# A change to a kernel

A Trainium2 kernel in Tile. Each change is traced through the code before it is run; then its result is given, and at the end why.

## The reference

~~~python
import numpy as np
import jax
import jax.numpy as jnp
def _softmax(x, axis=-1):
    return jax.nn.softmax(x, axis=axis)
def _gelu(x):
    return jax.nn.gelu(x, approximate=True)
def _silu(x):
    return jax.nn.silu(x)
def _sigmoid(x):
    return jax.nn.sigmoid(x)
def _layernorm(x, axis=-1, eps=1e-05):
    m = jnp.mean(x, axis=axis, keepdims=True)
    v = jnp.var(x, axis=axis, keepdims=True)
    return (x - m) / jnp.sqrt(v + eps)
def _scatter_add(tgt, idx, src, axis=0):
    return tgt.at[idx].add(src)
def _segment_sum(src, seg, n):
    return jax.ops.segment_sum(src, seg, n)
kernel_name = 'mk_adaln_d1_jaxref_r4_bd6188'
def setup_inputs(seed: int=0):
    np.random.seed(seed)
    _w = jnp.asarray
    def _L0_attn_setup():
        import jax, jax.numpy as jnp
        import numpy as np
        D_MODEL = 256
        N_HEADS = 16
        SEQ_LEN = 512
        BATCH = 4
        D_HEAD = D_MODEL // N_HEADS
        key = jax.random.key(seed)
        ks = jax.random.split(key, 5)
        s = 1.0 / np.sqrt(D_MODEL)
        x = jax.random.normal(ks[0], (BATCH, SEQ_LEN, D_MODEL), dtype=jnp.float32)
        W_qkv = jax.random.uniform(ks[1], (3 * D_MODEL, D_MODEL), jnp.float32, -s, s)
        b_qkv = jax.random.uniform(ks[2], (3 * D_MODEL,), jnp.float32, -s, s)
        W_o = jax.random.uniform(ks[3], (D_MODEL, D_MODEL), jnp.float32, -s, s)
        b_o = jax.random.uniform(ks[4], (D_MODEL,), jnp.float32, -s, s)
        return {'x': x, 'W_qkv': W_qkv, 'b_qkv': b_qkv, 'W_o': W_o, 'b_o': b_o}
    _L0_attn_in = _L0_attn_setup()
    def _L0_ffn_setup():
        import jax, jax.numpy as jnp
        import numpy as np
        D_MODEL, D_FF, N_EXPERTS, TOP_K = (256, 512, 8, 2)
        B, S = (2, 512)
        key = jax.random.key(seed)
        k1, k2, k3, k4 = jax.random.split(key, 4)
        scale = 0.02
        return {'x': jax.random.normal(k1, (B, S, D_MODEL), dtype=jnp.float32), 'gate_w': jax.random.normal(k2, (D_MODEL, N_EXPERTS), dtype=jnp.float32) * scale, 'w1': jax.random.normal(k3, (N_EXPERTS, D_MODEL, D_FF), dtype=jnp.float32) * scale, 'w2': jax.random.normal(k4, (N_EXPERTS, D_FF, D_MODEL), dtype=jnp.float32) * scale}
    _L0_ffn_in = _L0_ffn_setup()
    _L0_c = _w((lambda *s: np.random.randn(*s).astype(np.float32) * 0.05)(4, 256))
    _L0_wmod = _w((lambda *s: np.random.randn(*s).astype(np.float32) * 0.05)(256, 6 * 256) * 256 ** (-0.5))
    _d = {'L0_attn_x': _L0_attn_in['x'], 'L0_attn_W_qkv': _L0_attn_in['W_qkv'], 'L0_attn_b_qkv': _L0_attn_in['b_qkv'], 'L0_attn_W_o': _L0_attn_in['W_o'], 'L0_attn_b_o': _L0_attn_in['b_o'], 'L0_ffn_gate_w': _L0_ffn_in['gate_w'], 'L0_ffn_w1': _L0_ffn_in['w1'], 'L0_ffn_w2': _L0_ffn_in['w2'], 'L0_c': _L0_c, 'L0_wmod': _L0_wmod}
    _x0 = _d['L0_attn_x']
    _d['L0_attn_x'] = jax.random.normal(jax.random.fold_in(jax.random.key(seed), 1), (4, 1024, 256), dtype=_x0.dtype)
    del _x0
    return _d
def reference(L0_attn_x, L0_attn_W_qkv, L0_attn_b_qkv, L0_attn_W_o, L0_attn_b_o, L0_ffn_gate_w, L0_ffn_w1, L0_ffn_w2, L0_c, L0_wmod):
    def _L0_attn_ref(x, W_qkv, b_qkv, W_o, b_o):
        import jax, jax.numpy as jnp
        import numpy as np
        D_MODEL = 256
        N_HEADS = 16
        SEQ_LEN = 512
        BATCH = 4
        D_HEAD = D_MODEL // N_HEADS
        b, t, d = x.shape
        qkv = x @ W_qkv.T + b_qkv
        qkv = qkv.reshape(b, t, 3, N_HEADS, D_HEAD)
        Q, K, V = jnp.moveaxis(qkv, 2, 0)
        Q = Q.transpose(0, 2, 1, 3)
        K = K.transpose(0, 2, 1, 3)
        V = V.transpose(0, 2, 1, 3)
        scores = jnp.einsum('bhqd,bhkd->bhqk', Q, K) / np.sqrt(D_HEAD)
        causal = jnp.triu(jnp.full((t, t), -jnp.inf, dtype=scores.dtype), k=1)
        attn = jax.nn.softmax(scores + causal, axis=-1)
        O = jnp.einsum('bhqk,bhkd->bhqd', attn, V)
        O = O.transpose(0, 2, 1, 3).reshape(b, t, d)
        return O @ W_o.T + b_o
    def _L0_ffn_ref(x, gate_w, w1, w2):
        import jax, jax.numpy as jnp
        import numpy as np
        D_MODEL, D_FF, N_EXPERTS, TOP_K = (256, 512, 8, 2)
        B, S = (2, 512)
        router_logits = jnp.einsum('bsd,de->bse', x, gate_w)
        top_logits, top_idx = jax.lax.top_k(router_logits, TOP_K)
        top_w = jax.nn.softmax(top_logits, axis=-1)
        combine = jnp.sum(jax.nn.one_hot(top_idx, N_EXPERTS, dtype=x.dtype) * top_w[..., None], axis=-2)
        h = jax.nn.silu(jnp.einsum('bsd,edf->ebsf', x, w1))
        y = jnp.einsum('ebsf,efd->ebsd', h, w2)
        out = jnp.einsum('ebsd,bse->bsd', y, combine)
        return out
    x = L0_attn_x
    mod = (_silu(L0_c) @ L0_wmod).reshape(L0_c.shape[0], 6, 1, -1)
    sa, ca, ga, sb, cb, gb = (mod[:, 0], mod[:, 1], mod[:, 2], mod[:, 3], mod[:, 4], mod[:, 5])
    ga = (2 * (ga >= 0) - 1) * jnp.maximum(jnp.abs(ga), 0.25)
    gb = (2 * (gb >= 0) - 1) * jnp.maximum(jnp.abs(gb), 0.25)
    h = _layernorm(x, axis=-1) * (1 + ca) + sa
    x = x + ga * _L0_attn_ref(h, L0_attn_W_qkv, L0_attn_b_qkv, L0_attn_W_o, L0_attn_b_o)
    h = _layernorm(x, axis=-1) * (1 + cb) + sb
    x = x + gb * _L0_ffn_ref(h, L0_ffn_gate_w, L0_ffn_w1, L0_ffn_w2)
    return x
_drawn_inputs = setup_inputs
def setup_inputs(seed=0):
    import zlib
    import numpy as np
    out = dict(_drawn_inputs(seed))
    spreads = {}
    factors = {'L0_attn_W_qkv': 7.467,
     'L0_attn_b_qkv': 8.0,
     'L0_attn_W_o': 5.903,
     'L0_attn_b_o': 21.513,
     'L0_ffn_gate_w': 4.912,
     'L0_ffn_w1': 4.274,
     'L0_ffn_w2': 4.233,
     'L0_c': 3.062,
     'L0_wmod': 3.011}
    for name, (base, spread) in spreads.items():
        noise = np.random.default_rng([zlib.crc32(name.encode()), seed]).standard_normal(out[name].shape)
        drawn = base * np.exp(spread * noise) if base else spread * noise
        out[name] = jnp.asarray(drawn.astype(out[name].dtype))
    for name, factor in factors.items():
        out[name] = (out[name] * factor).astype(out[name].dtype)
    return out
~~~

## The kernel

This version passes the check below. Parts that the changes do not touch are left out, as marked.

~~~python
from collections import deque
from contextlib import ExitStack
import concourse.bass as bass
import concourse.tile as tile
from concourse import mybir
from concourse.masks import make_identity
from concourse._compat import with_exitstack
F32 = mybir.dt.float32
I32 = mybir.dt.int32
AF = mybir.ActivationFunctionType
ALU = mybir.AluOpType
AX = mybir.AxisListType
PSUM = bass.MemoryType.PSUM
DRAM = bass.MemoryType.DRAM
P = 128
D = 256
NDC = D // P
H = 16
DH = D // H
HW = 32
NQD = H * HW // P
E = 8
FF = 512
NFC = FF // P
BLK = 256
FW = 8
RW = D + 2
EPS = 1e-5
MASKED = -3.0e38
SCALE = 1.0 / DH**0.5
def layer_norm_stats(nc, pool, x_b, eps, tag):
    nt = x_b.shape[1]
    mv = pool.tile([P, nt, 2], F32, tag=f"mv{tag}", name=f"mv{tag}")
    for t in range(nt):
        st = pool.tile([P, 6], F32, tag=f"st{tag}", name=f"st{tag}")
        nc.vector.bn_stats(st, x_b[:, t, :])
        nc.vector.bn_aggr(mv[:, t, :], st)
    ve = pool.tile([P, nt], F32, tag=f"ve{tag}", name=f"ve{tag}")
    nc.vector.tensor_scalar(ve, mv[:, :, 1], EPS, None, ALU.add)
    rs = pool.tile([P, nt], F32, tag=f"rs{tag}", name=f"rs{tag}")
    nc.scalar.activation(rs, mv[:, :, 1], AF.Sqrt, bias=eps)
    nc.vector.reciprocal(rs, rs)
    nw = pool.tile([P, nt], F32, tag=f"nw{tag}", name=f"nw{tag}")
    nc.vector.tensor_tensor(nw, rs, rs, ALU.mult)
    nc.vector.tensor_tensor(nw, nw, ve, ALU.mult)
    nc.vector.tensor_scalar(nw, nw, -0.5, 1.5, ALU.mult, ALU.add)
    nc.vector.tensor_tensor(rs, rs, nw, ALU.mult)
    return mv, rs
def normalized(nc, pool, x_b, mv, rs, half, tag):
    xn = pool.tile([P, 4, D], F32, tag=f"xn{tag}", name=f"xn{tag}")
    for i in range(4):
        t = 4 * half + i
        nc.vector.tensor_scalar(
            xn[:, i, :], x_b[:, t, :], mv[:, t, 0:1], rs[:, t : t + 1], ALU.subtract, ALU.mult
        )
    return xn
def transposed(nc, ps, xn, dc, ident, out, scale, bias):
    for i in range(4):
        nc.tensor.transpose(ps[:, i * P : (i + 1) * P], xn[:, i, dc * P : (dc + 1) * P], ident)
    nc.scalar.activation(out, ps, AF.Identity, bias=bias, scale=scale)
@with_exitstack
def adaln_block_kernel(
# ... lines 63 to 78 left out
):
    nc = tc.nc
    B, T, _ = x.shape
    NT = T // P
    NH = T // 512
    NTOK = B * T
    NB = (2 * NTOK - E) // BLK + E
    JUNK = E * NTOK
    const = ctx.enter_context(tc.tile_pool(name="const", bufs=1))
    xpool = ctx.enter_context(tc.tile_pool(name="xpool", bufs=1))
    dram = ctx.enter_context(tc.tile_pool(name="dram", bufs=1, space=DRAM))
    slots = dram.tile([JUNK + BLK, RW], F32, name="slots")
    results = dram.tile([2 * NTOK, D], F32, name="results")
    def ctile(shape, name, dtype=F32):
        return const.tile(shape, dtype, tag=name, name=name)
    xs = [xpool.tile([P, NT, D], F32, tag=f"x{b}", name=f"x{b}") for b in range(B)]
# ... lines 95 to 100 left out
    extra = ctile([P, 1], "extra")
    nc.gpsimd.memset(extra, 0.0)
    for j in range(4):
        nc.gpsimd.affine_select(
            out=extra, in_=extra, compare_op=ALU.not_equal, fill=-1.0, base=-HW * j - DH,
            pattern=[[0, 1]], channel_multiplier=1,
        )
    cmask = ctile([P, 512], "cmask")
    nc.gpsimd.memset(cmask, 0.0)
    nc.gpsimd.affine_select(
        out=cmask[:, 512 - P : 512], in_=cmask[:, 512 - P : 512], compare_op=ALU.is_ge, fill=MASKED,
        base=0, pattern=[[-1, P]], channel_multiplier=1,
    )
    lower, upto = ctile([P, E, E], "lower"), ctile([P, E, E], "upto")
    for mask, op in ((lower, ALU.is_gt), (upto, ALU.is_ge)):
        nc.gpsimd.memset(mask, 1.0)
        nc.gpsimd.affine_select(
            out=mask, in_=mask, compare_op=op, fill=0.0, base=0,
            pattern=[[1, E], [-1, E]], channel_multiplier=0,
        )
    before, ones = ctile([P, P], "before"), ctile([P, P], "ones")
    nc.gpsimd.memset(ones, 1.0)
    nc.gpsimd.memset(before, 1.0)
    nc.gpsimd.affine_select(
        out=before, in_=before, compare_op=ALU.is_gt, fill=0.0, base=0,
        pattern=[[1, P]], channel_multiplier=-1,
    )
    def counted(pattern, name, base=0, channel=0):
        shape = [P, *(n for _, n in pattern)]
        i = ctile(shape, name + "_i", I32)
        nc.gpsimd.iota(i, pattern=pattern, base=base, channel_multiplier=channel)
        f = ctile(shape, name)
        nc.gpsimd.tensor_copy(f, i)
        return i, f
    goes = [counted([[P, B * NT]], f"goes{k}", k * NTOK, 1)[0] for k in range(2)]
# ... lines 136 to 139 left out
    cumt = ctile([P, NT + 1, E], "cumt")
    nc.gpsimd.memset(cumt, 0.0)
    eps = ctile([P, 1], "eps")
    nc.gpsimd.memset(eps, EPS)
    gates = ctile([P, B, 2, D], "gates")
    mods2 = ctile([P, B, 2, D], "mods2")
# ... lines 146 to 150 left out
    with tc.tile_pool(name="setup", bufs=1) as sp, tc.tile_pool(name="setup2", bufs=2) as sp2, tc.tile_pool(
        name="setup_ps", bufs=2, space=PSUM
    ) as sps:
        sc = sp.tile([P, NDC, B], F32, name="sc")
        nc.scalar.dma_start(out=sc, in_=cT.rearrange("(c p) b -> p c b", p=P))
        wm = sp.tile([P, NDC, 6 * D], F32, name="wm")
        nc.scalar.dma_start(out=wm, in_=wmod.rearrange("(c p) n -> p c n", p=P))
        for w, w_s in ((wq, wq_s), (wk, wk_s)):
            padded = sp2.tile([P, NDC, H, HW], F32, name="padded")
            nc.sync.dma_start(out=padded, in_=w.rearrange("(c p) (h w) -> p c h w", p=P, w=HW))
            nc.gpsimd.tensor_copy(w_s.rearrange("p c (h d) -> p c h d", d=DH), padded[:, :, :, 0:DH])
        nc.scalar.activation(sc, sc, AF.Silu)
        ps_m = sps.tile([P, 12, B], F32, name="ps_m")
        for n in range(12):
            for dc in range(NDC):
                nc.tensor.matmul(
                    ps_m[:, n, :], wm[:, dc, n * P : (n + 1) * P], sc[:, dc, :],
                    start=(dc == 0), stop=(dc == NDC - 1),
                )
        nc.vector.tensor_copy(modT, ps_m)
        nc.vector.tensor_scalar(scale1[:, 0:2, :], modT[:, 2:4, :], 1.0, None, ALU.add)
        scb = sp.tile([P, NDC, B, P], F32, name="scb")
        nc.vector.tensor_copy(scb, sc.unsqueeze(3).to_broadcast([P, NDC, B, P]))
        for b in range(B):
            ps_g = sps.tile([P, 2, D], F32, name="ps_g")
            for i, j in enumerate((2, 5)):
                for dc in range(NDC):
                    nc.tensor.matmul(
# ... lines 179 to 181 left out
            g = sp2.tile([P, 2, D], F32, name="g")
            nc.scalar.copy(g, ps_g)
            sg = sp2.tile([P, 2, D], F32, name="sg")
            nc.vector.tensor_scalar(sg, g, 0.0, 2.0, ALU.is_ge, ALU.mult)
            nc.vector.scalar_tensor_tensor(g, g, -1.0, g, ALU.mult, ALU.max)
            nc.vector.tensor_scalar(g, g, 0.25, None, ALU.max)
            nc.vector.scalar_tensor_tensor(gates[:, b, :, :], sg, -1.0, g, ALU.add, ALU.mult)
            ps_g = sps.tile([P, 2, D], F32, name="ps_g")
            for i, j in enumerate((4, 3)):
                for dc in range(NDC):
                    nc.tensor.matmul(
                        ps_g[:, i, :], scb[:, dc, b, :], wm[:, dc, j * D : (j + 1) * D],
                        start=(dc == 0), stop=(dc == NDC - 1),
                    )
            nc.vector.tensor_scalar(mods2[:, b, 0, :], ps_g[:, 0, :], 1.0, None, ALU.add)
            nc.scalar.copy(mods2[:, b, 1, :], ps_g[:, 1, :])
    blank = dram.tile([P * FW, RW], F32, name="blank")
    with tc.tile_pool(name="fill", bufs=1) as fp:
        fill = fp.tile([P, FW, RW], F32, name="fill")
        nc.gpsimd.memset(fill, 0.0)
        nc.gpsimd.iota(
            fill[:, :, D].bitcast(I32), pattern=[[0, FW]], base=2 * NTOK, channel_multiplier=0
        )
        nc.scalar.dma_start(out=blank.rearrange("(p j) d -> p j d", j=FW), in_=fill)
    FILLS = list(range(0, JUNK + BLK, P * FW))
    def fill_slots(r):
        n = min(P * FW, JUNK + BLK - r)
        nc.sync.dma_start(
            out=slots[r : r + n, :].rearrange("(p j) d -> p j d", j=FW),
            in_=blank[0:n, :].rearrange("(p j) d -> p j d", j=FW),
        )
    with ExitStack() as actx:
        def pool(name, bufs, **kw):
            return actx.enter_context(tc.tile_pool(name=name, bufs=bufs, **kw))
        apool = pool("apool", 1)
        ocp = pool("ocp", 2)
        nrm = pool("nrm", 2)
        wgp = pool("wgp", 1)
        small = pool("small", 3)
        xnp = pool("xnp", 1)
        htp = pool("htp", 1)
        qkc = pool("qkc", 2)
        pp = pool("pp", 6)
        mxp = pool("mxp", 3)
        dnp = actx.enter_context(tc.tile_pool(name="dnp", bufs=3, space=DRAM))
        ps_sc = pool("ps_sc", 1, space=PSUM)
        ps_av = pool("ps_av", 1, space=PSUM)
        def atile(shape, name):
            return apool.tile(shape, F32, tag=name, name=name)
        def load(ap_in, shape, name, eng=nc.sync):
            t = atile(shape, name)
            eng.dma_start(out=t, in_=ap_in)
            return t
        bq_s, bk_s = atile([P, 2], "bq_s"), atile([P, 2], "bk_s")
        for src, dst in ((bq, bq_s), (bk, bk_s)):
            for a in range(2):
                for j in range(4):
                    r = 64 * a + DH * j
                    nc.scalar.dma_start(out=dst[r : r + DH, :], in_=src[HW * j : HW * j + DH, a : NQD : 2])
        nc.vector.tensor_scalar(bq_s, bq_s, SCALE, None, ALU.mult)
        wv_s = load(wv.rearrange("(c p) n -> p c n", p=P), [P, NDC, D], "wv_s")
        bv_s = load(bv.partition_broadcast(P), [P, D], "bv_s", nc.scalar)
        for b in range(1, B):
            nc.sync.dma_start(out=xs[b], in_=x_view[b])
        wo_s = atile([P, 2, D], "wo_s")
        for h in range(H):
            r = DH * (h % 8)
            nc.sync.dma_start(out=wo_s[r : r + DH, h // 8, :], in_=wo[HW * h : HW * h + DH, :])
        bo_s = load(wo[DH : DH + 1, :].to_broadcast([P, D]), [P, D], "bo_s")
        nc.sync.dma_start(out=gw, in_=gate_w.rearrange("(c p) e -> p c e", p=P))
        vaug = [atile([P, NT, H, HW], f"vaug{i}") for i in range(2)]
        for v in vaug:
            nc.gpsimd.memset(v[:, :, :, DH:HW], 1.0)
        qTs = [atile([P, T], f"qT{i}") for i in range(3)]
        kTs = [atile([P, T], f"kT{i}") for i in range(3)]
        for i in range(3):
            nc.gpsimd.memset(qTs[i], 0.0)
            nc.scalar.copy(kTs[i], extra.to_broadcast([P, T]))
        unused = atile([P, 512], "unused")
        zrows = dnp.tile([4, T], F32, tag="zrows", name="zrows")
        nc.sync.dma_start(out=zrows, in_=qTs[0][0:4, :])
        st = {}
        RING = 7
        ring = ps_sc.tile([P, RING, 512], F32, tag="ring", name="ring")
        taken = 0
        def banks(n):
            nonlocal taken
            taken += n
            return [i % RING for i in range(taken - n, taken)]
        def runs(two):
            k, l = two
            if l == k + 1:
                return [(0, 2, ring[:, k : k + 2, :])]
            return [(0, 1, ring[:, k : k + 1, :]), (1, 1, ring[:, l : l + 1, :])]
        def misc():
            return ring[:, banks(1)[0], :]
        def ln_pieces(b):
            def begin():
                st["ln", b] = layer_norm_stats(nc, small, xs[b], eps, "a")
                st["hT", b] = htp.tile([P, NDC, T], F32, tag="hT", name="hT")
            def piece(half, dc):
                def run():
                    if dc == 0:
                        st["xn", b] = normalized(nc, xnp, xs[b], *st["ln", b], half, "a")
                    transposed(
                        nc, misc(), st["xn", b], dc, ident,
                        st["hT", b][:, dc, half * 512 : (half + 1) * 512],
                        scale1[:, dc, b : b + 1], modT[:, dc, b : b + 1],
                    )
                return run
            return [begin] + [piece(h, dc) for h in range(NH) for dc in range(NDC)]
        def v_pieces(b):
            def piece(t):
                def run():
                    ps = misc()
                    for dc in range(NDC):
                        nc.tensor.matmul(
                            ps[:, 0:D], st["hT", b][:, dc, t * P : (t + 1) * P], wv_s[:, dc, :],
                            start=(dc == 0), stop=(dc == NDC - 1),
                        )
                    nc.vector.tensor_tensor(
                        vaug[b % 2][:, t, :, 0:DH],
                        ps[:, 0:D].rearrange("p (h d) -> p h d", d=DH),
                        bv_s.rearrange("p (h d) -> p h d", d=DH),
                        ALU.add,
                    )
                return run
            return [piece(t) for t in range(NT)]
        def qk_pieces(b, c):
            def piece(which, half):
                def run():
                    if half == 0:
                        st[which, b, c] = qkc.tile([P, T], F32, tag=which, name=which)
                    w = wq_s if which == "qc" else wk_s
                    cols = slice(half * 512, (half + 1) * 512)
                    ps = misc()
                    for dc in range(NDC):
                        nc.tensor.matmul(
                            ps, w[:, dc, c * P : (c + 1) * P], st["hT", b][:, dc, cols],
                            start=(dc == 0), stop=(dc == NDC - 1),
                        )
                    bias, scale = (bq_s, SCALE) if which == "qc" else (bk_s, 1.0)
                    nc.scalar.activation(
                        st[which, b, c][:, cols], ps, AF.Identity, bias=bias[:, c : c + 1], scale=scale
                    )
                return run
            return [piece(w, half) for half in range(NH) for w in ("qc", "kc")]
        def spread(u):
            def run():
                b, qd = divmod(u, NQD)
                nc.sync.dma_start(out=qTs[u % 3][DH : P : HW, :], in_=zrows)
                for src, dst in ((st["qc", b, qd // 2], qTs[u % 3]), (st["kc", b, qd // 2], kTs[u % 3])):
                    for j in range(4):
                        r = 64 * (qd % 2) + DH * j
                        nc.sync.dma_start(out=dst[HW * j : HW * j + DH, :], in_=src[r : r + DH, :])
            return run
        m_steps = (
            [(3 - i, 0) for i in range(4)] + [(4 + i, 0) for i in range(4)] + [(7 - i, 1) for i in range(4)]
        )
        def m_matmul(u, i, j, k):
            qt, kb = m_steps[i]
            r = HW * j
            n = (qt % 4 + 1) * P if kb == qt // 4 else 512
            nc.tensor.matmul(
                ring[:, k, 0:n], qTs[u % 3][r : r + HW, qt * P : (qt + 1) * P],
                kTs[u % 3][r : r + HW, kb * 512 : kb * 512 + n], start=True, stop=True,
            )
        def m_read(u, i, pr, two):
            qt, kb = m_steps[i]
            half = qt // 4
            n = (qt % 4 + 1) * P
            if ("mx", u, half) not in st:
                st["mx", u, half] = mxp.tile([P, 4, 4], F32, tag="mx", name="mx")
            if half and ("mf", u) not in st:
                st["mf", u] = mxp.tile([P, 4, 4], F32, tag="mf", name="mf")
            if kb < half:
                for f, w, ps in runs(two):
                    nc.vector.tensor_reduce(
                        st["mf", u][:, 2 * pr + f : 2 * pr + f + w, qt - 4], ps, AX.X, ALU.max
                    )
                return
            for f, k in enumerate(two):
                j = 2 * pr + f
                nc.vector.tensor_tensor_reduce(
                    out=unused[:, 0:n], in0=ring[:, k, 0:n], in1=cmask[:, 512 - n : 512], scale=1.0,
                    scalar=st["mf", u][:, j, qt - 4 : qt - 3] if kb else MASKED, op0=ALU.add, op1=ALU.max,
                    accum_out=st["mx", u, half][:, j, qt % 4 : qt % 4 + 1],
                )
        def max_rows(u, half):
            def run():
                ps = misc()[0:16, 0:P]
                nc.tensor.transpose(ps, st["mx", u, half].rearrange("p j i -> p (j i)"), ident)
                rows = mxp.tile([16, P], F32, tag="rows", name="rows")
                nc.scalar.copy(rows, ps)
                nc.sync.dma_start(
                    out=qTs[u % 3][DH : P : HW, half * 512 : (half + 1) * 512], in_=rows
                )
            return run
        s_steps = [(qb, kt) for qb in range(NH) for kt in range(4 * qb + 4)]
        def s_matmul(u, i, j, k):
            qb, kt = s_steps[i]
            r0 = max(0, kt - 4 * qb) * P
            r = HW * j
            nc.tensor.matmul(
                ring[:, k, 0 : 512 - r0], kTs[u % 3][r : r + HW, kt * P : (kt + 1) * P],
                qTs[u % 3][r : r + HW, qb * 512 + r0 : (qb + 1) * 512], start=True, stop=True,
            )
        def s_read(i, two):
            qb, kt = s_steps[i]
            n = 512 - max(0, kt - 4 * qb) * P
            pt = pp.tile([P, 2, 512], F32, tag="pt", name="pt")
            for f, w, ps in runs(two):
                p = pt[:, f : f + w]
                if kt < 4 * qb:
                    nc.scalar.activation(p, ps, AF.Exp)
                    continue
                nc.scalar.activation(p[:, :, 0:P], ps[:, :, 0:P], AF.Relu, scale=-1.0)
                if n > P:
                    nc.scalar.activation(p[:, :, P:n], ps[:, :, P:n], AF.Exp)
                nc.scalar.activation(p[:, :, 0:P], p[:, :, 0:P], AF.Exp, scale=-1.0)
            if kt >= 4 * qb:
                nc.gpsimd.affine_select(
                    out=pt[:, :, 0:P], in_=pt[:, :, 0:P], compare_op=ALU.is_ge, fill=0.0, base=0,
                    pattern=[[0, 2], [1, P]], channel_multiplier=-1,
                )
            return pt
        def group(u, i, pr):
            s_two = banks(2)
            m_two = banks(2) if u + 1 < NU else None
            for f in range(2):
                s_matmul(u, i, 2 * pr + f, s_two[f])
                if m_two:
                    m_matmul(u + 1, i, 2 * (1 - pr) + f, m_two[f])
            pt = s_read(i, s_two)
            if m_two:
                m_read(u + 1, i, 1 - pr, m_two)
            return pt
        def av_step(u, i, pts):
            b, qd = divmod(u, NQD)
            qb, kt = s_steps[i]
            r0 = max(0, kt - 4 * qb) * P
            if kt == 0:
                st["av"] = ps_av.tile([P, 512], F32, tag="av", name="av")
            av = st["av"]
            for j in range(4):
                nc.tensor.matmul(
                    av[HW * j : HW * (j + 1), r0:512], vaug[b % 2][:, kt, 4 * qd + j, :],
                    pts[j // 2][:, j % 2, 0 : 512 - r0], start=(kt == 0), stop=(kt == 4 * qb + 3),
                )
            if kt < 4 * qb + 3:
                return []
            cols = slice(qb * 512, (qb + 1) * 512)
            ot = nrm.tile([P, 512], F32, tag="ot", name="ot")
            nc.scalar.copy(ot, av)
            if ("oc", b) not in st:
                st["oc", b] = ocp.tile([P, 2, T], F32, tag="oc", name="oc")
            oc = st["oc", b][:, qd // 2, :]
            at = 64 * (qd % 2)
            sums = nrm.tile([P, 16], F32, tag="sums", name="sums")
            nc.sync.dma_start(out=sums, in_=ot[DH : P : HW, :])
            for j in range(4):
                r = at + DH * j
                nc.sync.dma_start(out=oc[r : r + DH, cols], in_=ot[HW * j : HW * j + DH, :])
            def invert():
                nc.vector.reciprocal(sums, sums)
                inv = dnp.tile([4, 512], F32, tag="inv", name="inv")
                nc.sync.dma_start(out=inv.rearrange("j (c i) -> (j c) i", i=16), in_=sums)
                rec = nrm.tile([P, 512], F32, tag="rec", name="rec")
                nc.sync.dma_start(
                    out=rec[at : at + 64, :], in_=inv.unsqueeze(1).to_broadcast([4, DH, 512])
                )
                st["rec", u, qb] = rec
            def divide():
                rec = st.pop(("rec", u, qb))
                nc.gpsimd.tensor_tensor(
                    oc[at : at + 64, cols], oc[at : at + 64, cols], rec[at : at + 64, :], ALU.mult
                )
            return [invert, divide]
        def gated_wo(b):
            def run():
                st["wg", b] = wgp.tile([P, 2, D], F32, tag="wg", name="wg")
                nc.gpsimd.tensor_tensor(
                    st["wg", b], wo_s, gates[:, b, 0:1, :].to_broadcast([P, 2, D]), ALU.mult
                )
                bg = wgp.tile([P, D], F32, tag="bg", name="bg")
                nc.gpsimd.tensor_tensor(bg, bo_s, gates[:, b, 0, :], ALU.mult)
                for t in range(NT):
                    nc.gpsimd.tensor_tensor(xs[b][:, t, :], xs[b][:, t, :], bg, ALU.add)
            return run
        def wo_pieces(b):
            def piece(t):
                def run():
                    ps = misc()
                    for c in range(2):
                        nc.tensor.matmul(
                            ps[:, 0:D], st["oc", b][:, c, t * P : (t + 1) * P], st["wg", b][:, c, :],
                            start=(c == 0), stop=(c == 1),
                        )
                    nc.vector.tensor_tensor(xs[b][:, t, :], xs[b][:, t, :], ps[:, 0:D], ALU.add)
                return run
            return [piece(t) for t in range(NT)]
        for f in (
            ln_pieces(0) + qk_pieces(0, 0) + [spread(0)] + qk_pieces(0, 1)
            + [spread(1)] + v_pieces(0)
        ):
            f()
        for i in range(len(m_steps)):
            for pr in range(2):
                two = banks(2)
                for f in range(2):
                    m_matmul(0, i, 2 * pr + f, two[f])
                m_read(0, i, pr, two)
        max_rows(0, 0)()
        NU = B * NQD
        todo = deque([max_rows(0, 1)])
        soon = deque()
        pending = None
        step = 0
        def finish(av):
            for k, f in enumerate(av_step(*av)):
                soon.append((step + 2 + 2 * k, f))
        for u in range(NU):
            b, qd = divmod(u, NQD)
            if u + 2 < NU:
                todo.append(spread(u + 2))
            if qd == 1 and b > 0:
                todo.extend(wo_pieces(b - 1))
            if qd == 0 and b + 1 < B:
                todo.extend(ln_pieces(b + 1))
            if qd == 1 and b + 1 < B:
# ... lines 512 to 516 left out
            if qd == 2:
                todo.append(gated_wo(b))
            fills = deque(FILLS[3 * (u - 2) : 3 * (u - 1)] if u > 1 else [])
            for i in range(len(s_steps)):
                pts = []
                for pr in range(2):
                    pts.append(group(u, i, pr))
                    if pr == 0 and pending is not None:
                        finish(pending)
                if u + 1 < NU and m_steps[i] == (4, 0):
                    todo.appendleft(max_rows(u + 1, 0))
                pending = u, i, pts
# ... lines 529 to 534 left out
                step += 1
            if u + 1 < NU:
                todo.appendleft(max_rows(u + 1, 1))
        finish(pending)
# ... lines 539 to 543 left out
    with ExitStack() as ectx:
        def pool(name, bufs, **kw):
            return ectx.enter_context(tc.tile_pool(name=name, bufs=bufs, **kw))
# ... lines 547 to 554 left out
        op = pool("op", 6)
        ps_x = pool("ps_x", 2, space=PSUM)
        ps_h = pool("ps_h", 4, space=PSUM)
        ps_y = pool("ps_y", 2, space=PSUM)
        NJ = BLK // P
        st = {}
        def misc():
            return ps_x.tile([P, 512], F32, tag="x", name="ps_r")
        def route_pieces(b):
            def begin():
                st["ln2"] = layer_norm_stats(nc, rp, xs[b], eps, "b")
                st["hr"] = hrp.tile([P, NT, RW], F32, tag="hr", name="hr")
                st["lg"] = rp.tile([P, NT, E], F32, tag="lg", name="lg")
            def rows(half):
                def run():
                    mv, rs = st["ln2"]
                    for i in range(4):
                        t = 4 * half + i
                        row = st["hr"][:, t, 0:D]
                        nc.vector.scalar_tensor_tensor(
                            row, xs[b][:, t, :], mv[:, t, 0:1], mods2[:, b, 0, :], ALU.subtract, ALU.mult
                        )
                        nc.vector.scalar_tensor_tensor(
                            row, row, rs[:, t : t + 1], mods2[:, b, 1, :], ALU.mult, ALU.add
                        )
                return run
            def turned(half, dc):
                def run():
                    if dc == 0:
                        st["h2T"] = h2p.tile([P, NDC, 512], F32, tag="h2T", name="h2T")
                    ps = misc()
                    for i in range(4):
                        nc.tensor.transpose(
                            ps[:, i * P : (i + 1) * P], st["hr"][:, 4 * half + i, dc * P : (dc + 1) * P], ident
                        )
                    nc.scalar.copy(st["h2T"][:, dc, :], ps)
                return run
            def logits(half):
                def run():
                    ps = misc()
                    for i in range(4):
                        for dc in range(NDC):
                            nc.tensor.matmul(
                                ps[:, i * E : (i + 1) * E], st["h2T"][:, dc, i * P : (i + 1) * P], gw[:, dc, :],
                                start=(dc == 0), stop=(dc == NDC - 1),
                            )
                    nc.vector.tensor_copy(
                        st["lg"][:, 4 * half : 4 * half + 4, :],
                        ps[:, 0 : 4 * E].rearrange("p (i e) -> p i e", e=E),
                    )
# ... lines 605 to 609 left out
        def tmp(name, shape, dtype=F32):
            return rp.tile(shape, dtype, tag=name, name=name)
        def choose(b):
            lg = st["lg"]
            other = lg.unsqueeze(2).to_broadcast([P, NT, E, E])
            own = lg.unsqueeze(3).to_broadcast([P, NT, E, E])
            gt, eq = tmp("gt", [P, NT, E, E]), tmp("eq", [P, NT, E, E])
            nc.vector.tensor_tensor(gt, other, own, ALU.is_gt)
            nc.vector.tensor_tensor(eq, other, own, ALU.is_equal)
            nc.vector.tensor_tensor(eq, eq, lower.unsqueeze(1).to_broadcast([P, NT, E, E]), ALU.mult)
            nc.vector.tensor_tensor(gt, gt, eq, ALU.add)
            rank = tmp("rank", [P, NT, E])
            nc.vector.tensor_reduce(rank, gt, AX.X, ALU.add)
            sels, tops = [], []
            for k in range(2):
                s = tmp(f"sel{k}", [P, NT, E])
                nc.vector.tensor_scalar(s, rank, float(k), None, ALU.is_equal)
                pr = tmp(f"pr{k}", [P, NT, E])
                nc.vector.tensor_tensor(pr, s, lg, ALU.mult)
                top = tmp(f"top{k}", [P, NT])
                nc.vector.tensor_reduce(top, pr, AX.X, ALU.add)
                sels.append(s)
                tops.append(top)
            st["sels"] = sels
            ex = tmp("ex", [P, NT])
            nc.vector.tensor_tensor(ex, tops[1], tops[0], ALU.subtract)
            nc.scalar.activation(ex, ex, AF.Exp)
            wa = tmp("wa", [P, NT])
            nc.vector.tensor_scalar(wa, ex, 1.0, None, ALU.add)
            nc.vector.reciprocal(top_w[:, b, 0, :], wa)
            nc.vector.tensor_tensor(top_w[:, b, 1, :], top_w[:, b, 0, :], ex, ALU.mult)
        def place(b):
            sels = st["sels"]
            both = tmp("both", [P, NT, E])
            nc.vector.tensor_tensor(both, sels[0], sels[1], ALU.add)
            if b > 0:
                nc.vector.tensor_copy(cumt[:, 0, :], cumt[:, NT, :])
            for t in range(NT):
                nc.vector.tensor_tensor(cumt[:, t + 1, :], cumt[:, t, :], both[:, t, :], ALU.add)
            ps = misc()[:, 0 : NT * E]
            nc.tensor.matmul(ps, before, both.rearrange("p t e -> p (t e)"), start=True, stop=False)
            nc.tensor.matmul(ps, ones, cumt[:, 0:NT, :].rearrange("p t e -> p (t e)"), start=False, stop=True)
            at = tmp("at", [P, NT, E])
            nc.vector.tensor_tensor(
                at, ps.rearrange("p (t e) -> p t e", e=E), ebase.unsqueeze(1).to_broadcast([P, NT, E]), ALU.add
            )
            slot = tmp("slot", [P, 2, NT])
            for k in range(2):
                nc.vector.tensor_tensor(sels[k], sels[k], at, ALU.mult)
                nc.vector.tensor_reduce(slot[:, k, :], sels[k], AX.X, ALU.add)
            st["slot"] = tmp("sloti", [P, 2, NT], I32)
            nc.vector.tensor_copy(st["slot"], slot)
        def send(b, k):
            hr = st["hr"]
            nc.vector.tensor_copy(hr[:, :, D].bitcast(I32), goes[k][:, b * NT : (b + 1) * NT])
            nc.vector.tensor_copy(hr[:, :, D + 1], top_w[:, b, k, :])
            for t in range(NT):
                sent = nc.gpsimd.indirect_dma_start(
                    out=slots, out_offset=bass.IndirectOffsetOnAxis(ap=st["slot"][:, k, t : t + 1], axis=0),
                    in_=hr[:, t, :], in_offset=None,
                ).ins
                tc.declare_no_dep(sent, group="sent", reason="no two tokens have the same slot")
                tc.add_to_no_dep_group("sent", sent)
        for b in range(B):
            for f in route_pieces(b):
                f()
        ps = misc()[:, 0:E]
# ... lines 677 to 681 left out
        nc.vector.tensor_tensor(
            more, count.unsqueeze(2).to_broadcast([P, E, n_steps]),
            steps.unsqueeze(1).to_broadcast([P, E, n_steps]), ALU.is_gt,
        )
        nb = tmp("nb", [P, E])
        nc.vector.tensor_reduce(nb, more, AX.X, ALU.add)
        ends = tmp("ends", [P, E, E])
        nc.vector.tensor_tensor(ends, nb.unsqueeze(1).to_broadcast([P, E, E]), upto, ALU.mult)
        end = tmp("end", [P, E])
        nc.vector.tensor_reduce(end, ends, AX.X, ALU.add)
        past = tmp("past", [P, NB, E])
        nc.vector.tensor_tensor(
            past, blocks.unsqueeze(2).to_broadcast([P, NB, E]),
            end.unsqueeze(1).to_broadcast([P, NB, E]), ALU.is_ge,
        )
        expert, first = tmp("expert", [P, NB]), tmp("first", [P, NB])
        nc.vector.tensor_reduce(expert, past, AX.X, ALU.add)
        nc.vector.tensor_tensor(past, past, nb.unsqueeze(1).to_broadcast([P, NB, E]), ALU.mult)
        nc.vector.tensor_reduce(first, past, AX.X, ALU.add)
# ... lines 701 to 709 left out
        def fetch(i):
# ... lines 711 to 717 left out
            xb = xbp.tile([P, NJ, RW], F32, tag="xb", name="xb")
            nc.sync.dma_start(out=xb, in_=slots[bass.ds(r, BLK), :].rearrange("(p j) d -> p j d", j=NJ))
            wa = wp.tile([P, NDC, FF], F32, tag="wa", name="wa")
            nc.sync.dma_start(out=wa, in_=w1[bass.ds(e, 1)].rearrange("a (c p) f -> p (a c) f", p=P))
            wb = wp.tile([P, NFC, D], F32, tag="wb", name="wb")
            nc.sync.dma_start(out=wb, in_=w2[bass.ds(e, 1)].rearrange("a (c p) d -> p (a c) d", p=P))
            return xb, wa, wb
        def turned(xb):
            ps = ps_x.tile([P, NDC, BLK], F32, tag="x", name="ps_x")
            for dc in range(NDC):
                for j in range(NJ):
                    nc.tensor.transpose(ps[:, dc, j * P : (j + 1) * P], xb[:, j, dc * P : (dc + 1) * P], ident)
            xt = xtp.tile([P, NDC, BLK], F32, tag="xt", name="xt")
            nc.vector.tensor_copy(xt, ps)
            return xt
        def hidden(xt, w):
            hs = hp.tile([P, NFC, BLK], F32, tag="hs", name="hs")
            for f2 in range(NFC // 2):
                ps = ps_h.tile([P, 2, BLK], F32, tag="h", name="ps_h")
# ... lines 737 to 745 left out
        def answered(xb, hs, w):
            ps = ps_y.tile([P, NJ, D], F32, tag="y", name="ps_y")
# ... lines 748 to 753 left out
            y = yp.tile([P, NJ, D], F32, tag="y", name="y")
# ... lines 755 to 774 left out
        def results_of(n):
            b, half = divmod(n, 2)
            y = op.tile([P, 2, 4, D], F32, tag="yy", name="yy")
            for k in range(2):
                r = k * NTOK + b * T + half * 512
                (nc.sync, nc.scalar)[k].dma_start(
                    out=y[:, k], in_=results[r : r + 512, :].rearrange("(t p) d -> p t d", p=P)
                )
            return y
# ... lines 784 to 797 left out
def kernel(**inputs):
# ... lines 799 to 802 left out
    def by_head(m):
        padded = np.zeros((H, HW, m.shape[1]), m.dtype)
        padded[:, :DH] = m.reshape(H, DH, -1)
        return padded
# ... lines 807 to 828 left out
    for name, v in laid.items():
        v = np.ascontiguousarray(v)
        arrays[f"in_{name}_dram"] = v
        args.append(
            nc.dram_tensor(f"in_{name}_dram", v.shape, mybir.dt.from_np(v.dtype), kind="ExternalInput").ap()
        )
    args.append(nc.dram_tensor("out_0_dram", laid["x"].shape, F32, kind="ExternalOutput").ap())
# ... lines 836 to 840 left out
~~~

## The check

Each version is built for the chip and then run in the instruction-level simulator with its race detector on. The run must end, and the outputs must be finite and agree with the reference within bounds. A version can fail by a data race, a semaphore race, a deadlock, NaN or inf, wrong values, a read of memory that it has not written, or a refusal by the build. The simulator fills memory that was never written with NaN and refuses most reads of bytes that still belong to an earlier tile. Tile gives a tile its slot at its first write; tiles of one tag take their slots in the order in which the code first writes them, while other ready work may be reordered; a deadlock over slots is found when the kernel is built.

## Change 1, to the kernel above

~~~diff
--- before.py
+++ after.py
@@ -395,15 +395,8 @@
                 if kt < 4 * qb:
                     nc.scalar.activation(p, ps, AF.Exp)
                     continue
-                nc.scalar.activation(p[:, :, 0:P], ps[:, :, 0:P], AF.Relu, scale=-1.0)
-                if n > P:
-                    nc.scalar.activation(p[:, :, P:n], ps[:, :, P:n], AF.Exp)
-                nc.scalar.activation(p[:, :, 0:P], p[:, :, 0:P], AF.Exp, scale=-1.0)
-            if kt >= 4 * qb:
-                nc.gpsimd.affine_select(
-                    out=pt[:, :, 0:P], in_=pt[:, :, 0:P], compare_op=ALU.is_ge, fill=0.0, base=0,
-                    pattern=[[0, 2], [1, P]], channel_multiplier=-1,
-                )
+                nc.vector.tensor_tensor(ps[:, :, 0:P], ps[:, :, 0:P], cmask[:, 512-P:512].unsqueeze(1).to_broadcast([P, w, P]), ALU.add)
+                nc.scalar.activation(p[:, :, 0:n], ps[:, :, 0:n], AF.Exp)
             return pt
         def group(u, i, pr):
             s_two = banks(2)
~~~

### Trace

1. The diff has one hunk, in `s_read`.
   - Removed: the ScalarE `Relu` with scale -1, the `Exp` of `P:n`, and the final `Exp` with scale -1.
   - Removed: the `nc.gpsimd.affine_select` on `pt[:, :, 0:P]`.
   - Added: a VectorE add of `cmask[:, 512-P:512]` in place on `ps[:, :, 0:P]` (ring banks), then one `Exp` over `0:n` into `pt`.
   - No tag, pool or semaphore line changes.

2. Shapes. `runs(two)` gives `ring[:, k:k+2, :]` with w=2, or two single banks with w=1 when the pair wraps, such as (6, 0). The mask becomes [P, 1, P], then [P, w, P], matching `ps[:, :, 0:P]` in both forms. Does every byte read later get written? At i=0 (qb=0, kt=0) n=512; at kt=3 n=128; at the last step (1, 7) n=128. The `Exp` writes `0:n`, and `av_step` reads `0 : 512 - r0`, which is the same n. Covered.

3. Operand rules. The add has one PSUM input, one SBUF input and a fp32 PSUM output. The Trainium skill's PSUM page allows VectorE one PSUM tensor input and 4-byte writes. GpSimd no longer touches this path, and `cmask` is in SBUF. Legal.

4. Ordering. Could the added write meet another engine in the same bank? The chain is TensorE write, VectorE read and write, ScalarE read, all through `ring`, so Tile sees RAW and WAR on each bank and orders them. The other pair, `m_two`, sits in different banks of the seven. When bank k returns, its `start=True` matmul must follow the `Exp` read. VectorE writes leave the written bits alone, and that next matmul overwrites. No race and no slot cycle appears, since `ring` is one tile and `pt` has the same readers.

5. Mask contents. `cmask` last 128 columns: `pattern=[[-1, P]], channel_multiplier=1`, `is_ge`, so the expression is p - c. Zero stays where c <= p; `MASKED` fills where c > p. In `m_read` the matmul has `qTs` stationary, so p is a query and c a key: keys past the query are masked. That use is right.

6. In `s_matmul`, `kTs` is stationary and `qTs` moving, so p is a key and c a query. The removed select had `pattern=[[0, 2], [1, P]], channel_multiplier=-1`, keeping c - p >= 0. The added mask keeps c <= p. Sample: key p=5, query c=0 must be dropped, yet cmask[5, 0] = 0 keeps it. Key p=0, query c=5 must be kept, yet cmask[0, 5] = -3e38 drops it. The diagonal block is masked in the transposed sense, so probabilities are wrong in all diagonal blocks.

7. Is the result finite? Row 16 of `qTs` carries the maximum over permitted keys and `extra` gives -1, so ring holds s - max. For query 0, max is s00 alone, while keys 1..127 stay in with no `Relu` clamp. Size of s: a W_qkv entry has spread 0.0361*7.467 = 0.27, times sqrt(256) gives q and k about 4.3; 16 products over 4 give a score spread about 18.6. The largest of 127 such scores is near 48, less s00 with its own spread of 18.6: a difference with mean near 48 and spread near 22. fp32 exp overflows at 88.7, so a few percent per head. Over 4*16 = 64 query-0 rows, plus queries 1, 2 and so on, at least one overflow is likely.

8. Opposite end: query 127 in block 0 keeps only key 127, with s - max averaging about -48 and the same spread. Some rows reach below -88, giving a zero or tiny sum whose `reciprocal` can be inf.

9. Propagation. An inf in `pt` makes both `ot` and its sum inf; `reciprocal` gives 0, and `divide` multiplies inf by 0, which is NaN. This goes through `wo_pieces` into `xs` and the output. The add itself is safe: -3e38 plus a score of some tens stays finite, and its exp is 0.

10. Weighing: the transposed mask is certain and wrong on every schedule. Whether it shows first as non-finite or as finite wrong depends on the drawn values; the 64 heads with spread 18.6 and the missing clamp make an overflow or zero sum more likely than not, and it would be met during the run before any comparison. The forecast is a NaN or inf, with plain wrong values as the alternative.

Verdict before the run: it produces NaN or inf (chance of passing: 2 in 100).

### Result

The version produced NaN or inf.

~~~text
NonfiniteError: dt.float32@ring_379_set+3072:[[3584, 128], [1, 512]]_acted has 133 nonfinite elements, 0.20294189453125%
~~~

## Trying a fix

Step 6 found the fault and step 7 its overflow. Offset 3072 with row 3584 is bank 6 of `ring`, read as 128 by 512; 133 of 65536 elements is 0.2029%. A repair needs a key-by-query mask; `cmask` must stay for `m_read`.

~~~diff
--- before.py
+++ after.py
@@ -259,4 +259,10 @@
             nc.scalar.copy(kTs[i], extra.to_broadcast([P, T]))
         unused = atile([P, 512], "unused")
+        kmask = atile([P, P], "kmask")
+        nc.gpsimd.memset(kmask, 0.0)
+        nc.gpsimd.affine_select(
+            out=kmask, in_=kmask, compare_op=ALU.is_ge, fill=MASKED, base=0,
+            pattern=[[1, P]], channel_multiplier=-1,
+        )
         zrows = dnp.tile([4, T], F32, tag="zrows", name="zrows")
         nc.sync.dma_start(out=zrows, in_=qTs[0][0:4, :])
@@ -396,5 +402,5 @@
                     nc.scalar.activation(p, ps, AF.Exp)
                     continue
-                nc.vector.tensor_tensor(ps[:, :, 0:P], ps[:, :, 0:P], cmask[:, 512-P:512].unsqueeze(1).to_broadcast([P, w, P]), ALU.add)
+                nc.vector.tensor_tensor(ps[:, :, 0:P], ps[:, :, 0:P], kmask.unsqueeze(1).to_broadcast([P, w, P]), ALU.add)
                 nc.scalar.activation(p[:, :, 0:n], ps[:, :, 0:n], AF.Exp)
             return pt
~~~

`kmask` keeps c >= p, as the removed select did. Forbidden scores become about -3e38 before `Exp` and give 0; permitted ones are at most about 0, so no clamp is needed, and every query keeps its own key. The tile adds 512 bytes per partition in `apool`, which closes after attention. The printed tiles live during attention total roughly 198 KiB of about 208, so left-out constants are the main risk. Tile orders the in-place add on `ring` with its neighbours. Chance of passing: 91 in 100.

The patched version passed the check.

The build and the simulator accept `kmask`, so space in `apool` was no obstacle; the forecast had rested in part on left-out constants. The patch cures the fault and keeps the whole change: the add on VectorE, one `Exp`, and neither the clamp nor the select on GpSimd. It gives up 512 bytes per partition during attention. `m_read` rightly keeps `cmask`. The patched version was not run on a chip.

## Why change 1 failed

A causal mask must follow the operands of its own matmul: the stationary operand gives the partitions, the moving one the columns. `s_matmul` and `m_matmul` swap `kTs` and `qTs`, so their masks are transposes of each other. Before the change the select had the key-by-query sense, and the `Relu` and `Exp` pair with scale -1 bounded the exponent at 0 before masking. The code decides this. A chip would be harmed: the code computes attention under the transposed mask whatever runs it.

The trace in hindsight. The forecast was right. Step 6 decided it by setting the mask's orientation against the operands of `s_matmul`, and step 7 supplied the overflow. Recounted: 0.0361 × 7.467 = 0.27, times 16 gives 4.3, and 4.3² × sqrt(16) / 4 gives about 18.6.

The result shows nonfinite values before any comparison, as step 10 expected, and bears out step 7's likely overflow. Step 8's zero sum and step 9's inf × 0 were not reached, since the run stopped earlier. The patched version has neither fault: its mask keeps the permitted keys and lowers the others before `Exp`, so the removed clamp is not needed. Step 7's rate rested on an estimate of the spread.

To carry over. When a causal mask tile is reused on another matmul's output, check which operand is stationary there, and so whether partitions are queries or keys. When a clamp before `Exp` is removed, check that the subtracted maximum covers every entry the new mask keeps.
